# A change to a kernel

A Trainium2 kernel in raw Bass. Each change is traced through the code before it is run; then its result is given, and at the end why.

## The inputs

The reference program's inputs, by name, type and shape:

~~~text
L0_attn_x: float32 [4, 512, 256]
L0_attn_w_qa: float32 [256, 192]
L0_attn_q_norm_w: float32 [192]
L0_attn_w_qb: float32 [192, 3072]
L0_attn_w_kva: float32 [256, 128]
L0_attn_kv_norm_w: float32 [64]
L0_attn_w_kvb: float32 [64, 4096]
L0_attn_w_o: float32 [2048, 256]
L0_ffn_gate_w: float32 [64, 256]
L0_ffn_experts_w1: float32 [64, 176, 256]
L0_ffn_experts_w2: float32 [64, 256, 176]
L0_ffn_shared_gate_up: float32 [704, 256]
L0_ffn_shared_down: float32 [256, 352]
L1_attn_in_proj_w: float32 [1160, 256]
L1_attn_conv_w: float32 [512, 1, 4]
L1_attn_conv_b: float32 [512]
L1_attn_out_proj_w: float32 [256, 512]
L1_attn_A_log: float32 [8]
L1_attn_D_skip: float32 [512]
L1_attn_dt_bias: float32 [8]
L1_ffn_gate_w: float32 [704, 256]
L1_ffn_up_w: float32 [704, 256]
L1_ffn_down_w: float32 [256, 704]
L1_ffn_gate_s: float32 [704]
L1_ffn_up_s: float32 [704]
L1_ffn_down_s: float32 [256]
~~~

## The kernel

This version passes the check below. Parts that the changes do not touch are left out, as marked.

~~~python
import math
from contextlib import ExitStack
import numpy as np
import concourse.bass as bass
from concourse import mybir
F32 = mybir.dt.float32
BF16 = mybir.dt.bfloat16
ALU = mybir.AluOpType
ACT = mybir.ActivationFunctionType
AX = mybir.AxisListType
P = 128
BATCH, SEQ, DIM = 4, 512, 256
TOKENS = BATCH * SEQ
TILES = TOKENS // P
TB = SEQ // P
# ... lines 16 to 43 left out
def build(nc, a, out):
    ctx = ExitStack()
    with ctx:
# ... lines 47 to 94 left out
        r2 = sb("r2", [P, 14336])
# ... lines 96 to 106 left out
        def carve(arena, at, shape, parts=P):
# ... lines 108 to 155 left out
        before, e = carve(scratch, e, (TB + 1, EXPERTS))
# ... lines 157 to 222 left out
        def issue_loads(sp):
# ... lines 224 to 236 left out
            for c, (lo, n) in enumerate(SH_CHUNKS):
# ... lines 238 to 320 left out
        def norm_tensor(pe, N, b, of, k, at=None):
# ... lines 322 to 326 left out
        def norm_evacuate(eng, copy, N, b, k, at=None):
# ... lines 328 to 360 left out
        A = {k: sem(f"a_{k}") for k in
             ("pad", "proj", "sq", "ms", "root", "inv", "cq", "kr", "rope_a", "kv", "vt", "v",
              "q", "qs", "rope_p", "rope_pa", "rope_v", "rope_va", "qt", "qte",
              "s", "max", "exp", "rr", "norm", "pt", "pte", "pv", "ote", "y", "res")}
        NU = HG * TB
# ... lines 366 to 383 left out
        def att_tensor(pe):
            def project(b):
                need(pe, A["exp"], NU * GROUPS * b)
# ... lines 387 to 440 left out
            def scores(g, u):
                i, h = u // HG, u % HG
                n = (i + 1) * P
                need(pe, A["exp"], NU * g + u - 3)
# ... lines 445 to 558 left out
        def att_scalar(act):
# ... lines 560 to 585 left out
            def exps(g, u):
# ... lines 587 to 589 left out
                nc.scalar.activation(prob[:, u % 4, 0:(i + 1) * P], bank[SCORE[u % 4]][:, 0:(i + 1) * P], ACT.Exp,
                                     bias=negmax[:, u:u + 1], scale=1.0,
                                     accum_out=rowsum[:, u:u + 1]).then_inc(A["exp"], 1)
# ... lines 593 to 641 left out
        def att_vector(dve, route):
# ... lines 643 to 670 left out
            def first_ropes(b):
                for n, i in enumerate((1, 3)):
# ... lines 673 to 718 left out
            def inverse_sum(g, u):
                dve.wait_ge(A["exp"], NU * g + u + 1)
# ... lines 721 to 748 left out
                elif u < 0 and not first:
                    evacuate(g - 1, u + NU)
                if 1 <= at <= NU:
                    normalize(g, at - 1)
                elif at == 0 and not first:
                    normalize(g - 1, NU - 1)
            def row(b):
                for hg in range(GROUPS):
                    g = b * GROUPS + hg
                    for at in range(NU):
                        if at == 0 and hg:
                            inverse_sum(g - 1, NU - 1)
                        slot(g, at)
                        if b:
                            route_slot(b - 1, hg, at)
                for at in range(NU, NU + LAG):
                    slot(b * GROUPS + GROUPS - 1, at)
            rope_keys(0)
            inverse(0, 0)
            latents(0, 0)
            inverse(0, 1)
            latents(0, 1)
            first_ropes(0)
            for b in range(BATCH):
                more = b + 1 < BATCH
                row(b)
                if more:
                    rope_keys(b + 1)
                    inverse(b + 1, 0)
                residual(b, 0)
                if more:
                    inverse(b + 1, 1)
                    latents(b + 1, 0)
                stats_of(b, 0)
                residual(b, 1)
                if more:
                    latents(b + 1, 1)
                stats_of(b, 1)
                residual(b, 2)
                stats_of(b, 2)
                residual(b, 3)
                stats_of(b, 3)
                norm_variance(dve, N1, b)
                need(dve, M["sent"], 16 * TB * TOPK * b)
                norm_apply(dve, N1, b, xn1)
                if more:
                    first_ropes(b + 1)
        def rope(api, eng, i, parts_done, n_parts, done, tmp):
            q = qs[:, i, :].rearrange("p (h c) -> p h c", h=HG)
            ta = tmp[:, 0, :].rearrange("p (h c) -> p h c", h=HG)
            tb = tmp[:, 1, :].rearrange("p (h c) -> p h c", h=HG)
            half = DR // 2
            c = cosq[:, i, :].unsqueeze(1).to_broadcast([P, HG, DR])
            s1 = sinq[:, i, 0:half].unsqueeze(1).to_broadcast([P, HG, half])
            s2 = sinq[:, i, half:DR].unsqueeze(1).to_broadcast([P, HG, half])
            api.tensor_tensor(ta, q[:, :, KVL:QE], c, ALU.mult).then_inc(parts_done, 1)
            api.tensor_tensor(tb[:, :, 0:half], q[:, :, KVL + half:QE], s1, ALU.mult).then_inc(parts_done, 1)
            api.tensor_tensor(tb[:, :, half:DR], q[:, :, KVL:KVL + half], s2, ALU.mult).then_inc(parts_done, 1)
            eng.wait_ge(parts_done, n_parts)
            api.tensor_tensor(q[:, :, KVL:QE], ta, tb, ALU.add).then_inc(done, 1)
        def att_pool(pool):
            nc.gpsimd.memset(wqe2[QL2:P], 0.0).then_inc(A["pad"], 1)
            nc.gpsimd.memset(cq2[QL2:P], 0.0).then_inc(A["pad"], 1)
            n = 0
            def turn(g, i):
                nonlocal n
                pool.wait_ge(A["qs"], TB * g + i + 1)
                need(pool, A["rope_p"], n)
                rope(nc.gpsimd, pool, i, A["rope_pa"], 3 * n + 3, A["rope_p"], qtmp)
                n += 1
            for b in range(BATCH):
                for i in (0, 2):
                    turn(GROUPS * b, i)
                for hg in range(1, GROUPS):
                    for i in range(TB):
                        turn(GROUPS * b + hg, i)
                        if b and hg == GROUPS - 1:
                            if i == 0:
                                send_ready(pool, b - 1)
                            send(b - 1, 2 * i)
# ... lines 829 to 837 stand in the diff
             ("sent", "tr", "trc", "up", "hid", "down", "ey", "out", "used",
              "sgate", "sup", "ssil", "shid", "sdown", "sacc")}
        ZERO_PARTS = 4
        zeroed = [sem(f"m_zeroed{h}") for h in range(2)]
        MCREDIT = ("tr", "trc", "up", "hid", "down", "ey")
        loaded_rows = [sem(f"m_rows{j}") for j in range(LOOP_TILES)]
        loaded_tile = [sem(f"m_tile{j}") for j in range(LOOP_TILES)]
        gathered = [sem(f"m_gath{j}") for j in range(2)]
        def route_logits(pe, c, at):
            pe.wait_ge(N1.done["row"], KC * (c + 1))
            for i in range(TB):
                t = TB * c + i
                for k in range(KC):
                    last = nc.tensor.matmul(bank[at][:, i * EXPERTS:(i + 1) * EXPERTS], xnT[:, k, t * P:(t + 1) * P],
                                            gateT[:, k, :], start=(k == 0), stop=(k == KC - 1))
            last.then_inc(R["lg"], 1)
        def route_counts(pe, c, at):
            pe.wait_ge(R["mask"], c + 1)
            chosen = mask.rearrange("p t e -> p (t e)")
            nc.tensor.matmul(bank[at][:, 0:TB * EXPERTS], le, chosen, start=True, stop=True)
            nc.tensor.matmul(bank[at][:, TB * EXPERTS:], ones[:], chosen, start=True, stop=True)\
                .then_inc(R["count"], 1)
        def route_exp(act, c):
            act.wait_ge(R["sub"], c + 1)
            nc.scalar.activation(comb, comb, ACT.Exp).then_inc(R["exp"], 1)
        class Route:
            def __init__(self, dve):
                self.dve = dve
                self.steps = 0
            def step(self, ins):
                self.steps += 1
                ins.then_inc(R["step"], 1)
                self.dve.wait_ge(R["step"], self.steps)
            def begin(self):
                self.step(nc.vector.memset(before[:, 0, :], 0.0))
            def top(self, c, at):
                self.step(nc.vector.memset(lgs[:, :, EXPERTS:EXPERTS + 2], -LOW))
                self.dve.wait_ge(R["lg"], c + 1)
                nc.vector.tensor_copy(lgs[:, :, 0:EXPERTS], bank[at][:, 0:TB * EXPERTS]
                                      .rearrange("p (t e) -> p t e", t=TB)).then_inc(R["lgs"], 1)
                self.dve.wait_ge(R["lgs"], c + 1)
                for i in range(TB):
                    last = nc.vector.max(top8[:, i, :], lgs[:, i, 0:EXPERTS])
                self.step(last)
            def relative(self, c):
                nc.vector.tensor_tensor(comb, lgs[:, :, 0:EXPERTS], top8[:, :, 0:1].to_broadcast([P, TB, EXPERTS]),
                                        ALU.subtract).then_inc(R["sub"], 1)
                self.dve.wait_ge(R["sub"], c + 1)
                self.step(nc.vector.memset(top8[:, :, TOPK:8], -LOW))
            def select(self, c, tiles):
                for i in tiles:
                    last = nc.vector.match_replace(taken_pad[:, i, :], top8[:, i, :], lgs[:, i, :], LOW)
                self.step(last)
            def chosen(self, c):
                nc.vector.tensor_scalar(mask, taken_pad[:, :, 0:EXPERTS], 0.9 * LOW, None, ALU.is_lt)\
                    .then_inc(R["mask"], 1)
                self.dve.wait_ge(R["mask"], c + 1)
            def running(self, c, at, tiles):
                if tiles[0] == 0:
                    self.dve.wait_ge(R["count"], c + 1)
                    if c:
                        self.step(nc.vector.tensor_copy(before[:, 0, :], before[:, TB, :]))
                for i in tiles:
                    n = (TB + i) * EXPERTS
                    self.step(nc.vector.tensor_tensor(before[:, i + 1, :], before[:, i, :], bank[at][:, n:n + EXPERTS],
                                                      ALU.add))
            def ranks(self, c, at):
                nc.vector.tensor_tensor(key, before[:, 0:TB, :], bank[at][:, 0:TB * EXPERTS]
                                        .rearrange("p (t e) -> p t e", t=TB), ALU.add).then_inc(R["ranked"], 1)
                self.dve.wait_ge(R["ranked"], c + 1)
            def upper(self, c):
                self.step(nc.vector.tensor_scalar(taken, key, 1.0 * SPAN, 1.0 * UPPER, ALU.is_gt, ALU.mult))
                self.step(nc.vector.tensor_tensor(key, key, taken, ALU.add))
            def downward(self, c):
                self.step(nc.vector.tensor_tensor(key, above.unsqueeze(1).to_broadcast([P, TB, EXPERTS]), key,
                                                  ALU.subtract))
                self.step(nc.vector.tensor_tensor(key, key, mask, ALU.mult))
            def nearest(self, c):
                for i in range(TB):
                    last = nc.vector.max(near8[:, i, :], key[:, i, :])
# ... lines 918 to 921 left out
            def shares(self, c):
                self.dve.wait_ge(R["exp"], c + 1)
# ... lines 924 to 976 left out
        def send(c, n):
            t, k = TB * c + n // TOPK, n % TOPK
            nc.gpsimd.indirect_dma_start(
                sent[:, :], bass.IndirectOffsetOnAxis(ap=slots[:, t, k:k + 1], axis=0),
                xn1[:, n // TOPK, :], None).then_inc(M["sent"], 16)
# ... lines 982 to 1125 left out
        def shared_up(pe, b, chunks):
            if b == 0 and chunks[0] == 0:
                pe.wait_ge(A["exp"], NU * GROUPS * BATCH)
# ... lines 1129 to 1141 left out
        def shared_down(pe, b):
# ... lines 1143 to 1145 left out
            for i in range(TB):
# ... lines 1147 to 1150 left out
                for c, (lo, w) in enumerate(SH_CHUNKS):
# ... lines 1152 to 1176 left out
        S = {k: sem(f"s_{k}") for k in
             ("aneg", "pad", "br", "brc", "tap", "conv", "act", "z", "zs", "bcd", "bcde", "dt", "dexp", "dln", "adt",
              "xt", "bct", "bcte", "cum", "es", "au", "seg", "lt", "g", "gm", "mt", "xd1", "xd", "skip",
              "st0", "decay", "st", "yo", "yb", "y1", "ysum", "y4", "out", "res")}
# ... lines 1181 to 1191 left out
        def scale_down(pool):
            for c, (lo, w) in enumerate(FF_CHUNKS):
# ... lines 1194 to 1248 left out
        def ff_down(pe, f, i, at, ahead):
# ... lines 1250 to 1253 left out
            for c, (lo, w) in enumerate(FF_CHUNKS):
# ... lines 1255 to 1275 left out
        def ssm_tensor(pe):
# ... lines 1277 to 1320 left out
            def sums(b):
                pe.wait_ge(S["adt"], b + 1)
                pe.wait_ge(S["xd1"], TB * b + 2)
                for m, w in enumerate((le, gt, ones[:])):
# ... lines 1325 to 1727 left out
        def _(sp):
# ... lines 1729 to 1731 left out
            for h, first in enumerate((0, UPPER + SPAN)):
# ... lines 1733 to 1752 left out
        def _(pool):
# ... lines 1754 to 1767 left out
            for n in range(TB * TOPK):
                send(BATCH - 1, n)
# ... lines 1770 to 1983 left out
~~~

## The check

Each version is built for the chip and then run in the instruction-level simulator with its race detector on. The run must end, and the outputs must be finite and agree with the reference within bounds. A version can fail by a data race, a semaphore race, a deadlock, NaN or inf, wrong values, a read of memory that it has not written, or a refusal by the build. The simulator fills memory that was never written with NaN and refuses most reads of bytes that still belong to an earlier tile.

## Change 1, to the kernel above

~~~diff
--- before.py
+++ after.py
@@ -829,9 +829,9 @@
                             send(b - 1, 2 * i + 1)
                 if b:
                     g = GROUPS * b + GROUPS - 1
-                    for u in range(NU):
-                        pool.wait_ge(A["exp"], NU * g + u + 1)
-                        send(b - 1, 2 * TB + u)
+                    for n, at in enumerate([*range(8 - NU, 0), *range(1, NU, 2)]):
+                        pool.wait_ge(A["exp"], NU * g + at + 1)
+                        send(b - 1, 2 * TB + n)
         R = {k: sem(f"r_{k}") for k in
              ("lg", "lgs", "step", "sub", "exp", "mask", "count", "ranked", "slots", "ends", "row", "trips")}
         M = {k: sem(f"m_{k}") for k in
~~~

### Trace

1. One hunk, in `att_pool`, inside `if b:` after the rope turns. The loop over `u in range(NU)` becomes a loop over `enumerate([*range(8 - NU, 0), *range(1, NU, 2)])`. The wait on `A["exp"]` now uses `at`, and the index given to `send` is `2 * TB + n`. It touches `A["exp"]`, `M["sent"]`, `slots`, `xn1` and the DRAM tensor `sent`.

2. Sends needed per row. `TB = SEQ // P` = 4. `send(c, n)` sets `t, k = TB * c + n // TOPK, n % TOPK` and reads `xn1[:, n // TOPK, :]`. A row has `TB * TOPK` sends, as in `for n in range(TB * TOPK): send(BATCH - 1, n)`. The vector engine waits with `need(dve, M["sent"], 16 * TB * TOPK * b)` before `norm_apply(dve, N1, b, xn1)`. The inner loop issues `2 * i` and `2 * i + 1` for i = 0..3, so n = 0..7. The old tail issued n = 8..8+NU-1. The wait needs the totals to match: 8 + NU = 4·TOPK.

3. Value of NU. `NU = HG * TB` = 4·HG. The lines that set HG and TOPK are left out. From step 2, HG = TOPK - 2. `memset(top8[:, :, TOPK:8], -LOW)` needs TOPK below 8 to be a non-empty slice. The candidates (TOPK, HG, NU) are (3, 1, 4), (4, 2, 8), (5, 3, 12), (6, 4, 16) and (7, 5, 20). The printed lines do not select one, so the new list is counted for each.

4. Length of the new list. `range(8 - NU, 0)` has max(0, NU - 8) entries, and `range(1, NU, 2)` has NU/2.
NU = 4: 0 + 2 = 2, against 4.
NU = 8: 0 + 4 = 4, against 8.
NU = 12: 4 + 6 = 10, against 12.
NU = 16: 8 + 8 = 16, against 16.
NU = 20: 12 + 10 = 22, against 20.
Only NU = 16 keeps the count, and there the list is -8..-1, 1, 3, ..., 15. At NU = 4 or 8 the first range is empty, so the expression has a purpose only for NU above 8. An exact match at 16 with the literal 8 points to HG = 4, TOPK = 6. With NU = 4, 8 or 12, `M["sent"]` would stop short of `16 * TB * TOPK * b` at b = 1 and the vector engine would hang. The trace continues with NU = 16.

5. Indices and counts at NU = 16. n runs 0..15, so the sends are 8..23, with `n // TOPK` from 1 to 3 and k from 0 to 5. This is the same set in the same order as before. Each adds 16, so a row adds 24·16 = 384 = `16 * 4 * 6`. The vector wait at b = 1, 2, 3 is 384, 768, 1152 and is met only by all sends of rows up to b - 1.

6. Wait values. With g = GROUPS·b + GROUPS - 1 and base = 16g, the old waits were base+1..base+16. The new ones are base-7 (n = 0), base-6, ..., base (n = 7), base+2 (n = 8), ..., base+16 (n = 15). All are positive for b ≥ 1, and each is at most the old value: n = 8 had base+9, n = 15 keeps base+16. `A["exp"]` is incremented by 1 per `exps` activation on ScalarE and only counts up in the printed lines. A wait reachable before stays reachable, so no new cycle forms.

7. Do earlier sends read `slots` or `xn1` too soon? The `A["exp"]` increments come from an activation that writes `prob` and `rowsum`, neither of which `send` reads. `send_ready(pool, b - 1)` runs at i == 0 of the last group, ahead of every send of the row on the same queue. Its body is left out. Send 7 already reads `xn1[:, 1, :]` and tile 1 of `slots` behind that call alone. `xn1` for row b - 1 is written by `norm_apply` before `row(b)` in vector program order. `send_ready` takes the row and no tile, which indicates one wait for all four tiles. One gap remains: `route_slot` is not printed, so the trip at which `slots` is finished cannot be located.

8. Can the next writer or another send collide? `norm_apply(dve, N1, b, xn1)` still sits behind the full `M["sent"]` count, and earlier issue only lengthens that margin. The Trainium skill, "DMA: Bandwidth & Descriptors", warns that DMAs sharing a semaphore prove nothing at partial counts. This wait is on the full total, and row b's sends need the `xn1` written after it. Up to eight sends may now issue back to back into `sent`, as sends 0..7 do in pairs. Their rows come from `slots[:, t, k]`, which the change does not alter.

9. Weighing. The one serious fault is a short count on `M["sent"]`, a certain deadlock if NU is 4, 8 or 12; step 4 makes 16 the likely value. The riskiest new access is the earlier read of `slots[:, t, k:k + 1]` for tiles 2 and 3, closed by `send_ready(pool, b - 1)`. The forecast is that the `A["exp"]` waits only pace the sends and the version passes.

Verdict before the run: it passes the check (chance of passing: 77 in 100).

### Result

The version failed with a data race.

~~~text
RaceCondition: Single-core race (core 0)
READ(r2) without proper synchronization with prior op WRITE(r2) which is Pool instruction #148, but this READ is only synchronized with Pool instructions through #129.
Prior Instruction I-771 :  PL TensorTensor wait:S[a_rope_p]>=15 out=[dt.float32@r2_set+13568:[[14336, 128], [1, 256]]] in=[dt.float32@r2_set+11584:[[14336, 128], [128, 4], [1, 64]], dt.float32@tables_set+512:[[2148, 128], [0, 4], [1, 64]]] op=AluOpType.mult  update:S[a_rope_pa]++1
Current Instruction I-775 :  PL TensorTensor wait:S[a_rope_pa]>=48 out=[dt.float32@r2_set+11584:[[14336, 128], [128, 4], [1, 64]]] in=[dt.float32@r2_set+13568:[[14336, 128], [1, 256]], dt.float32@r2_set+13824:[[14336, 128], [1, 256]]] op=AluOpType.add  update:S[a_rope_p]++1
~~~

## Trying a fix

I-775, the closing add of `rope` on Pool, reads `qtmp` in `r2`; I-771, Pool #148, is that turn's first multiply. The add waits for `a_rope_pa` >= 48, which is `3 * n + 3` with n = 15, and I-771 waits for `a_rope_p` >= 15. The changed loop binds `n` in `att_pool`, the variable that `turn` counts with through `nonlocal n`. A list of 16 entries leaves it at 15. Row 2's first turn then asks for counts that earlier turns likely reached, so its add need not await its own multiplies. From the add of row 1's last turn, two paired sends, 16 tail sends and one multiply make 19 instructions, matching #129 to #148. The turn counter must survive the loop; renaming the loop index suffices. `first_ropes` and `running` bind their own local `n`.

~~~diff
--- before.py
+++ after.py
@@ -830,7 +830,7 @@
                 if b:
                     g = GROUPS * b + GROUPS - 1
-                    for n, at in enumerate([*range(8 - NU, 0), *range(1, NU, 2)]):
+                    for j, at in enumerate([*range(8 - NU, 0), *range(1, NU, 2)]):
                         pool.wait_ge(A["exp"], NU * g + at + 1)
-                        send(b - 1, 2 * TB + n)
+                        send(b - 1, 2 * TB + j)
         R = {k: sem(f"r_{k}") for k in
              ("lg", "lgs", "step", "sub", "exp", "mask", "count", "ranked", "slots", "ends", "row", "trips")}
~~~

With the index named `j`, `n` again grows by one per turn over all rows, so every `rope` waits for its own three multiplies and `need` for the previous add. The sends and their earlier `A["exp"]` waits stay as the change set them. The remaining risk is that an early send of tiles 2 and 3 reads `slots` too soon. Row 1's tail sends precede the reported pair on Pool and drew no message, so that risk looks small. Chance of passing: 92 in 100.

The patched version passed the check.

The pass confirms that the overwritten turn counter was the fault; the patched version was not run on a chip. The rename cures it and gives up nothing: the new list and the earlier sends stay, and no wait is added. GROUPS is not printed, but the failed run bears out "likely reached". Two rows hold `2 * (2 + 4 * (GROUPS - 1))` turns, which is 12 at GROUPS = 2 and 20 at GROUPS = 3. I-771 got past `a_rope_p` >= 15, so at least 20 turns precede row 2, and their 60 multiplies cover the count of 48. The printed lines show no other place to mend.

## Why change 1 failed

A Python loop target rebinds the name in its enclosing function, and a closure that declares the name `nonlocal` shares it. The old loop used `u`, so the counter matched the increments already issued, and each count could be met only with the turn's own multiplies.

On a chip the wait is equally void. Writer and reader cover the same 128 partitions, so each core reads what it wrote itself.

The trace in hindsight. Step 1 missed the place: "It touches `A["exp"]`, `M["sent"]`, `slots`, `xn1` and the DRAM tensor `sent`" leaves out `n`. Step 5, "n runs 0..15", treated `n` as a fresh name without looking for it in the enclosing function. No step visited `turn`, although `n = 0`, `nonlocal n`, `need(pool, A["rope_p"], n)` and `3 * n + 3` stand just above the hunk.

The counts in steps 2 to 6 recount correctly, and the dimension of 4 in I-771's input confirms HG = 4. Step 9's "one serious fault", the short count on `M["sent"]`, does not arise at NU = 16. Step 9 is false in calling it the only one and in forecasting a pass. The patched version keeps the same list and the same early reads of `slots` and `xn1`, and the simulator did not object to them.

To carry over. When a change introduces or renames a loop variable in kernel-building code, search the enclosing function and its closures for that name. If it is a counter that feeds semaphore waits, recompute the wait values of the first trip after the loop.
